# A change to a kernel

A Trainium2 kernel in raw Bass for eight cores. Each change is traced through the code before it is run; then its result is given, and at the end why.

## The inputs

From the reference program:

~~~python
kernel_name = 'mk_adj_resnorm_d4_adj_r2_98d504'
~~~

The reference program's inputs, by name, type and shape, before any split over the cores:

~~~text
x: float32 [2048, 512]
adj: float32 [2048, 2048]
L1_gnn_rel_pair_index: int32 [10000, 2]
L1_gnn_Wq: float32 [512, 512]
L1_gnn_bq: float32 [512]
L1_gnn_Wk: float32 [512, 512]
L1_gnn_bk: float32 [512]
L2_gnn_adj_scaling_factor: float32 []
L2_gnn_weight: float32 [512, 512]
L2_gnn_wgt_alpha: float32 []
L2_gnn_act_alpha: float32 []
L2_gnn_act_alpha2: float32 []
L3_gnn_W_q: float32 [512, 512]
L3_gnn_b_q: float32 [512]
L3_gnn_W_k: float32 [512, 512]
L3_gnn_b_k: float32 [512]
L3_gnn_W_v: float32 [512, 512]
L3_gnn_b_v: float32 [512]
~~~

## The kernel

This version passes the check below. Parts that the changes do not touch are left out, as marked.

~~~python
from contextlib import ExitStack
import numpy as np
import concourse.bass as bass
import concourse.mybir as mybir
FP32 = mybir.dt.float32
FP16 = mybir.dt.float16
INT32 = mybir.dt.int32
ALU = mybir.AluOpType
ACT = mybir.ActivationFunctionType
AX = mybir.AxisListType
CORES = 8
P = 128
N = 2048
D = 512
T = N // P
OWN = T // CORES
K4 = D // P
HALF = N // 2
HT = HALF // P
# ... lines 20 to 24 left out
S64 = 64.0
# ... lines 26 to 43 left out
FILLERS = (((7, 0, 1, 0), (7, 1, 2, 1), (7, 2, 3, 2), (7, 3, 4, 3)),
           ((8, 0, 2, 4), (8, 2, 4, 5), (8, 4, 6, 6), (8, 6, 8, 7)),
           ((9, 0, 2, 8), (9, 2, 4, 9), (9, 4, 6, 10), (9, 6, 8, 11), (9, 8, 10, 12)),
           ((10, 0, 2, 13), (10, 2, 6, 14)))
T_BANKS, CI_BANK = (4, 5), 2
# ... lines 49 to 55 stand in the diff
SCORES_AT = (5, 6)
def ds(i, n):
    return bass.ds(i, n)
def wait_apart(eng, semaphore, n, waited):
    eng.wait_ge(semaphore, n)
    eng.sem_inc(waited, 1)
def convolve(pe, mem, m, b, tiles):
    for k in tiles:
        for h in range(2):
            w = mem.big[:, ds(m, 1), (h * T + k) * P:(h * T + k + 1) * P].rearrange("p a b -> p (a b)")
            last = pe.matmul(mem.psum[:, b, :], w, mem.sup[:, k, :], start=(k == 0 and h == 0),
                             stop=(k == T - 1 and h == 1), skip_group_check=True)
# ... lines 68 to 71 left out
def weights_high(act, mem, loaded):
    act.wait_ge(mem.sem("weights_in"), loaded)
    for v, pair in zip(mem.raw, mem.weight_pairs):
        act.activation(pair[:, 0], v, ACT.Copy, scale=S64).then_inc(mem.sem("weights_high"), 1)
# ... lines 76 to 81 left out
class Memory:
# ... lines 83 to 86 left out
        self.psum = ctx.enter_context(nc.psum_tensor("psum", [P, 8, 512], FP32))
# ... lines 88 to 103 left out
    def clear_sems(self):
        self.nc.clear_and_free_semaphores(list(self.sems.values()))
# ... lines 106 to 125 left out
def structured(nc, mem, a, x2_dram, rows_dram, out, flag, out_stored, CT, CHUNKS):
    mem.at = mem.at_first
    SLOTS_CHOSEN = (CT - OWN) * P
    OTHERS = T - OWN
    CHUNK = CT * P // CHUNKS
    CJ = CHUNK // P
    scores_at = SCORES_AT[:CHUNKS - 1]
    psum, ident, carve, col = mem.psum, mem.ident, mem.carve, mem.col
    def S(name):
        return mem.sem(f"slots{CT}_{name}")
# ... lines 136 to 162 left out
    ones = carve(72704, [P], FP16)
    node_of = carve(72960, [CT - OWN], FP32).bitcast(INT32)
    d_sel, d_turned = carve(73056, [CT], FP32), carve(73120, [P], FP32)[0:CT, :]
# ... lines 166 to 170 left out
    rows = [carve(57344 + 4 * CT * P * i, [CT * P], FP32) for i in range(OWN)]
    h3buf = [carve(74752 + 2048 * b, [D], FP32) for b in range(2)]
    smask = [carve(at, [CHUNK], FP16) for at in (78848, 70656, 71680)]
    after = pair_b.rearrange("p k h d -> p (k h d)")
# ... lines 175 to 189 left out
    wv_raw, wv = late(18432, [K4, D], FP32), late(26624, [2, K4, D], FP16)
    bv_raw, bv = late(34816, [D], FP32)[0:1, :], late(49152, [2, D], FP16)[0:1]
    att = [late(36864 + 2048 * i, [D], FP32) for i in range(OWN)]
    att_pair = [late(40960 + 2048 * i, [2, D], FP16) for i in range(OWN)]
    attT = [late(45056 + 2048 * i, [2 * K4, P], FP16) for i in range(OWN)]
    a_diag, r, d64, y_scale, e, dz = (col(T) for _ in range(6))
    row_sum, count, beta, miss, f_col = (col(T) for _ in range(5))
    alpha, newton, asym, lone = e, f_col, dz, a_diag
    deg = col()
    stats, mv, ve, g = col(6), col(2), col(), col()
# ... lines 200 to 208 left out
    ci, tops = y_scale[:, 0:2], e[:, 1:1 + CHUNKS * OWN]
    top_early, bias_early, bias_last, top = (dz[:, OWN * i:OWN * (i + 1)] for i in range(4))
# ... lines 211 to 241 left out
    def bank_free(s):
        if s >= THIRD:
            m = s - THIRD
            return ("h_made", T - 1 + m) if m < 2 else ("h3_made", m - 1)
# ... lines 246 to 248 left out
            users = [b for b in range(HT)] + [bank(n) for n in range(SECOND)]
            until = HT + s if s < SECOND else T
            return "w_made", max(n + 1 for n in range(until) if users[n] == bank(s))
        return "h_made", s - 3 - SECOND + 1
    def b_turned(t, k):
        return B[:, k, t * P:(t + 1) * P] if t < OWN else bT[t % 2][:, k, :]
    z_bank = (4, 5)
    UNITS = [(i, c) for i in range(OWN) for c in range(CHUNKS - 1)] + [(i, CHUNKS - 1) for i in range(OWN)]
    EARLY = OWN * (CHUNKS - 1)
    free_first, free_last = CT % 2, (CT - 1) % 2
    pT_bank, last_pv_bank, attT_bank = (2, free_first), (free_last, 3), (4, free_first, 5, free_last)
    jump_marks = []
    def jump_ahead(eng):
        jump_marks.append((eng, eng.mark_branch_hint_location()))
    with nc.Block() as block:
        @block.sync
        def _(sp):
# ... lines 266 to 305 left out
            sp.dma_start(wv_raw, a["W_vT"].rearrange("(k p) d -> p k d", p=P)).then_inc(S("wv_in"), 16)
            sp.dma_start(bv_raw, a["b_v"]).then_inc(S("bv_in"), 16)
            for i in range(OWN):
                sp.wait_ge(S("out_made"), i + 1)
                sp.dma_start(out[i * P:(i + 1) * P, :], att[i]).then_inc(out_stored, 16)
        @block.gpsimd
        def _(pool):
            jump_ahead(pool)
            step = [0]
            def chained(ins):
                step[0] += 1
                ins.then_inc(S("pool_chain"), 1)
                pool.wait_ge(S("pool_chain"), step[0])
# ... lines 319 to 349 left out
            for m in range(T):
                pool.wait_ge(S("aggr"), m + 1)
# ... lines 352 to 354 left out
                if m == CHOICE_AT - 1:
# ... lines 356 to 358 left out
                    pool.memset(ones, 1.0).then_inc(S("choice_setup"), 1)
# ... lines 360 to 385 left out
            for m in range(CT + OWN):
                pool.wait_ge(S("aggr"), T + m + 1)
# ... lines 388 to 393 left out
        def _(act):
# ... lines 395 to 407 left out
            def v1_high(k):
                act.wait_ge(S(f"x_in{k % 8}"), 16 * (k // 8 + 1))
                act.wait_ge(S("dz"), k + 1)
                act.activation(v1[:, k, 0, :], x[:, k, :], ACT.Copy, scale=dz[:, k:k + 1]).then_inc(S("v1_high"), 1)
# ... lines 412 to 427 left out
            act.activation(minus_quarter, quarter, ACT.Copy, scale=-1.0).then_inc(S("quarter"), 1)
# ... lines 429 to 441 left out
            def support(m):
# ... lines 443 to 445 left out
                act.activation(sbuf, psum[:, 6 + m % 2, :], ACT.Relu, scale=c_sup).then_inc(S("s_a"), 1)
            def v3_high(m):
                act.wait_ge(S("s_c"), m + 1)
                act.activation(v3[:, m, 0, :], sbuf, ACT.Copy, scale=d64[:, m:m + 1]).then_inc(S("v3_high"), 1)
            def weight_high(n, half):
                act.wait_ge(S("raw3_in"), 16 * (n + 1))
                part = slice(2 * half, 2 * half + 2)
                act.activation((wk, wq)[n][:, 0, part], raw3[:, part], ACT.Copy, scale=S64).then_inc(S("w3_high"), 1)
# ... lines 454 to 490 left out
            def x3_high(m):
                act.wait_ge(S("x3_made"), m + 1)
                act.activation(x3[:, m, 0, :], h3buf[m % 2], ACT.Copy).then_inc(S("x3_high"), 1)
# ... lines 494 to 503 left out
            def numerators(n):
# ... lines 505 to 508 left out
                act.activation(part, part, ACT.Exp, bias=bias, scale=1.0 / ZS,
                               accum_out=totals[:, CHUNKS * i + c:CHUNKS * i + c + 1]).then_inc(S("exp"), 1)
                act.wait_ge(S("exp"), n + 1)
                act.activation(p_pair[i][:, 0, c * CHUNK:(c + 1) * CHUNK], part, ACT.Copy).then_inc(S("p_high"), 1)
            x3_high(0)
            for m in range(OWN, CT):
# ... lines 515 to 525 left out
                turned(m + 1, 0)
                xT_out(m - 1)
                turned(m + 1, 1)
                if m == CT - 2:
                    act.wait_ge(S("rows_made"), OWN * OWN)
# ... lines 531 to 537 stand in the diff
                    act.activation(bv[:, 0, :], bv_raw, ACT.Copy, scale=S64).then_inc(S("bv_high"), 1)
            x3_high(CT - 1)
            xT_out(CT - 1)
            for n in range(EARLY, len(UNITS)):
                numerators(n)
            act.wait_ge(S("below"), 1)
            act.activation(weight, below, ACT.Exp, scale=1.0 / ZS).then_inc(S("weight"), 1)
            def attended_early(i):
                act.wait_ge(S("pv_early"), i + 1)
                act.wait_ge(S("scales"), 1)
                act.activation(att[i], psum[:, 6 + i, :], ACT.Copy, scale=early_scale[:, i:i + 1])\
                    .then_inc(S("att_early"), 1)
            def att_high(i):
                act.wait_ge(S("att"), i + 1)
                act.activation(att_pair[i][:, 0, :], att[i], ACT.Copy).then_inc(S("att_high"), 1)
            def attT_out(i, h):
                n = 2 * i + h
                act.wait_ge(S("attT_psum"), n + 1)
                act.activation(attT[i][:, K4 * h:K4 * (h + 1), :], mem.bank16(attT_bank[n])[:, 0:K4, :], ACT.Copy)\
                    .then_inc(S("attT"), 1)
# ... lines 558 to 564 left out
        def _(dve):
            jump_ahead(dve)
            step = [0]
            def chained(ins):
                step[0] += 1
                ins.then_inc(S("dve_chain"), 1)
                dve.wait_ge(S("dve_chain"), step[0])
            def b_rows(k):
# ... lines 573 to 575 left out
                dve.tensor_scalar(B[:, k, k * P:N], stage[k % SLOTS][:, k * P:N], 0.0, 0.0, ALU.not_equal, ALU.add,
                                  accum_out=count[:, k:k + 1]).then_inc(S("B_made"), 1)
# ... lines 578 to 591 left out
            def first_out(i):
# ... lines 593 to 597 left out
                if i in fillers:
                    n, end = fillers[i]
# ... lines 600 to 609 left out
            def weight_mean():
# ... lines 611 to 614 left out
                dve.bn_aggr(wmv, wstats).then_inc(S("w_part_mean"), 1)
# ... lines 616 to 648 left out
            def symmetric(i):
                for n in (CHECK + 2 * unit_of[i], CHECK + 2 * unit_of[i] + 1):
                    dve.wait_ge(S(f"rows_in{n % SLOTS}"), landed(n))
                dve.scalar_tensor_tensor(turned_slot(i), turned_slot(i), 1.0, plain_slot(i), ALU.mult, ALU.not_equal,
                                         accum_out=asym[:, i:i + 1]).then_inc(S("asym"), 1)
            def scaled(i):
                if i == 0:
                    dve.wait_ge(S("r_row"), 16)
                dve.scalar_tensor_tensor(plain_slot(i), plain_slot(i), r[:, i:i + 1], r_row[:, i * P:N], ALU.mult,
                                         ALU.mult, accum_out=rho_sum[:, i:i + 1]).then_inc(S("rho"), 1)
# ... lines 659 to 695 left out
            def moments(buf, made, n):
                dve.wait_ge(S(made), n + 1)
                chained(dve.bn_stats(stats, buf))
                dve.bn_aggr(mv, stats).then_inc(S("aggr"), 1)
# ... lines 700 to 747 left out
            def choice(b):
                if b:
                    dve.wait_ge(S("d_slots"), b)
                for n in range(BATCH * b, min(BATCH * (b + 1), OTHERS)):
                    end = min(SLOTS_CHOSEN, P * (n + 1))
# ... lines 753 to 755 left out
            def slot_scales():
# ... lines 757 to 760 left out
                dve.tensor_copy(d_sel[:, 0:OWN], d64[:, 0:OWN]).then_inc(S("d_sel"), 1)
                dve.wait_ge(S("d_sel"), 1)
# ... lines 763 to 767 left out
            def verdict():
                dve.wait_ge(S("miss"), T)
                chained(dve.tensor_scalar(good, d64, S64 * 0.9999, None, ALU.is_lt))
                chained(dve.tensor_scalar(lone, lone, LONE, None, ALU.is_lt))
                chained(dve.tensor_tensor(good, good, lone, ALU.max))
                chained(dve.tensor_tensor(count, count, rho_sum, ALU.subtract))
                chained(dve.tensor_tensor(count, count, count, ALU.mult))
                chained(dve.tensor_scalar(count, count, 0.25, None, ALU.is_lt))
                chained(dve.tensor_tensor(good, good, count, ALU.mult))
                chained(dve.tensor_scalar(asym, asym, 0.5, None, ALU.is_lt))
                chained(dve.tensor_tensor(good, good, asym, ALU.mult))
                chained(dve.tensor_scalar(miss, miss, MISS, None, ALU.is_le))
                chained(dve.tensor_tensor(good, good, miss, ALU.mult))
                chained(dve.tensor_scalar(miss, d64, 0.99, None, ALU.is_gt))
                chained(dve.tensor_tensor(good, good, miss, ALU.mult))
                chained(dve.tensor_scalar(miss, d64, 2.0 * S64, None, ALU.is_lt))
                chained(dve.tensor_tensor(good, good, miss, ALU.mult))
                chained(dve.tensor_tensor(wtmp[0], r_act, r_act, ALU.mult))
                chained(dve.tensor_scalar(wtmp[0], wtmp[0], 35.0, None, ALU.is_le))
                chained(dve.tensor_scalar(good, good, wtmp[0], fits_all, ALU.mult, ALU.mult))
                chained(dve.reduce_sum(good_rows, good, axis=AX.X))
# ... lines 789 to 795 left out
            def weight_low(n, half):
                dve.wait_ge(S("w3_high"), 2 * n + half + 1)
# ... lines 798 to 843 left out
            def x3_made(m):
                h = h3buf[m % 2]
# ... lines 846 to 852 left out
                dve.scalar_tensor_tensor(h, psum[:, bank(THIRD + m), :], f_sel[:, m:m + 1],
                                         x[:, m, :], ALU.mult, ALU.add)\
                    .then_inc(S("h3_made"), 1)
                moments(h, "h3_made", m)
                if m == 0:
                    compared(OWN + 1)
                if m == 1:
                    x3_low(0)
# ... lines 861 to 866 stand in the diff
                dve.wait_ge(S("x3_high"), m + 1)
                dve.tensor_tensor(x3[:, m, 1, :], h3buf[m % 2], x3[:, m, 0, :], ALU.subtract).then_inc(S("x3_low"), 1)
            def low_of(pair, high, low, n):
                dve.wait_ge(S(high), n + 1)
                dve.tensor_tensor(pair[:, 1, n, :], tmp[n % 2], pair[:, 0, n, :], ALU.subtract).then_inc(S(low), 1)
# ... lines 872 to 881 left out
            def t_out():
# ... lines 883 to 892 left out
                dve.tensor_scalar(ci, psum[:, CI_BANK, 0:OWN], SCALE, None, ALU.mult).then_inc(S("ci"), 1)
                dve.wait_ge(S("ci"), 1)
# ... lines 895 to 898 left out
            def masked(c, i):
                dve.wait_ge(S("rows_made"), OWN * CT if c == CHUNKS - 1 else OWN * (c + 1) * CJ)
                chained(dve.tensor_scalar(smask[c // (CHUNKS - 1) * (i + 1)], rows[i][:, c * CHUNK:(c + 1) * CHUNK], 0.0,
                                          ZS * MASKED, ALU.is_equal, ALU.mult))
            def scored(c, i):
                n = c * OWN + i
                part = rows[i][:, c * CHUNK:(c + 1) * CHUNK]
                dve.wait_ge(S("z"), n + 1)
                dve.scalar_tensor_tensor(part, psum[:, z_bank[i], 0:CHUNK], ci[:, i:i + 1], part, ALU.add, ALU.mult)\
                    .then_inc(S("scored"), 1)
                dve.wait_ge(S("scored"), n + 1)
                dve.tensor_tensor_reduce(out=part, in0=part, in1=smask[c // (CHUNKS - 1) * (i + 1)], scale=1.0,
# ... lines 911 to 916 stand in the diff
            def p_low(n):
                i, c = UNITS[n]
                part = slice(c * CHUNK, (c + 1) * CHUNK)
                dve.wait_ge(S("p_high"), n + 1)
                dve.tensor_tensor(p_pair[i][:, 1, part], rows[i][:, part], p_pair[i][:, 0, part], ALU.subtract)\
                    .then_inc(S("p_low"), 1)
            def pT_out(n):
                i, c = UNITS[n]
                dve.wait_ge(S("pT_psum"), n + 1)
                dve.tensor_copy(pT[i][:, :, CJ * c:CJ * (c + 1), :].rearrange("p h j c -> p h (j c)"),
                                mem.bank16(pT_bank[n % 2])[:, 0:2 * CJ, :].rearrange("p (h j) c -> p h (j c)", h=2))\
                    .then_inc(S("pT_made"), 1)
            x3_made(0)
            for m in range(1, CT):
# ... lines 931 to 933 left out
                    for t in range(OWN + 1):
                        own_rows(t)
                    bias_pair()
                    weight_low(1, 0)
                    weight_low(1, 1)
# ... lines 939 to 950 stand in the diff
                        masked(c, i)
                        scored(c, i)
                        if c == CHUNKS - 2:
                            chained(dve.tensor_reduce(top_early[:, i:i + 1], tops[:, CHUNKS * i:CHUNKS * (i + 1) - 1],
                                                      axis=AX.X, op=ALU.max))
                            bias_of(bias_early[:, i:i + 1], top_early[:, i:i + 1])
                if m == CT - 2:
                    for n in range(EARLY):
                        p_low(n)
                    for i in range(OWN):
# ... lines 961 to 975 stand in the diff
            p_low(EARLY)
            chained(dve.tensor_tensor(top, top_early, top_last, ALU.max))
            chained(dve.tensor_tensor(below[:, 0:OWN], top_early, top, ALU.subtract))
            dve.tensor_tensor(below[:, OWN:2 * OWN], top_last, top, ALU.subtract).then_inc(S("below"), 1)
            pT_out(EARLY)
            p_low(EARLY + 1)
            chained(dve.tensor_reduce(part_total, total_parts[:, :, 0:CHUNKS - 1], axis=AX.X, op=ALU.add))
            dve.wait_ge(S("weight"), 1)
            chained(dve.tensor_tensor(part_total, part_total, weight[:, 0:OWN], ALU.mult))
            chained(dve.tensor_tensor(total, total_parts[:, :, CHUNKS - 1], weight[:, OWN:2 * OWN], ALU.mult))
# ... lines 986 to 990 left out
            def attended(i):
# ... lines 992 to 995 left out
                dve.scalar_tensor_tensor(att[i], psum[:, last_pv_bank[i], :], last_scale[:, i:i + 1], att[i], ALU.mult,
                                         ALU.add).then_inc(S("att"), 1)
            def own_x3(i):
                chained(dve.tensor_tensor(h3buf[i], x3[:, i, 0, :], x3[:, i, 1, :], ALU.add))
                dve.tensor_scalar(h3buf[i], h3buf[i], S64, None, ALU.mult).then_inc(S("own_x3"), 1)
            def att_low(i):
                dve.wait_ge(S("att"), i + 1)
# ... lines 1003 to 1017 stand in the diff
            own_x3(0)
            att_low(0)
            chained(dve.tensor_scalar(top_good, top, 0.9 * ZS * MASKED, None, ALU.is_gt))
            chained(dve.tensor_tensor(good_all, top_good[:, 0:1], top_good[:, 1:2], ALU.mult))
# ... lines 1022 to 1030 left out
        def _(pe):
# ... lines 1032 to 1037 left out
            def filler(n, i, first, end, till):
                if first == 0:
                    pe.wait_ge(*((S("part_sum"), n) if n else (S("r_turned"), 1)))
                for k in range(first, end):
                    for h in range(2):
                        last = pe.matmul(psum[:, RESIDENT, :], B[:, k, i * P:(i + 1) * P], v1[:, k, h, :],
                                         start=(k == 0 and h == 0), stop=(k == till - 1 and h == 1),
                                         skip_group_check=True)
                if end == till:
                    last.then_inc(S("part_psum"), 1)
            def first_block():
                pe.wait_ge(S("B_made"), 1)
                for h in range(2):
                    pe.wait_ge(S(("v1_high", "v1_low")[h]), 1)
                    for j in range(RESIDENT):
                        pe.matmul(psum[:, j, :], B[:, 0, j * P:(j + 1) * P], v1[:, 0, h, :], start=(h == 0), stop=False,
                                  skip_group_check=True)
            for k in range(T):
# ... lines 1056 to 1058 left out
                for j in range(RESIDENT if k else 0):
                    for h in range(2):
                        last = pe.matmul(psum[:, j, :], B[:, k, j * P:(j + 1) * P], v1[:, k, h, :],
                                         start=(k == 0 and h == 0), stop=(k == T - 1 and h == 1),
                                         skip_group_check=True)
# ... lines 1064 to 1069 left out
            def product(s, i, v, ready, tiles, done, first=0):
# ... lines 1071 to 1073 left out
                for k in tiles:
                    if ready:
                        pe.wait_ge(S(ready), k + 1)
                    for h in range(2):
                        last = pe.matmul(psum[:, bank(s), :], B[:, k, i * P:(i + 1) * P], v[:, k, h, :],
                                         start=(k == first and h == 0), stop=(k == T - 1 and h == 1),
                                         skip_group_check=True)
# ... lines 1081 to 1083 left out
            for i in range(RESIDENT, T):
                first = fillers[i][1] if i in fillers else 0
# ... lines 1086 to 1124 left out
            def d_slots(b):
                pe.wait_ge(S("one_hot"), b + 1)
                pe.wait_ge(S("d_parts"), 1)
                for n in range(BATCH * b, min(BATCH * (b + 1), OTHERS)):
                    for t in range(min(n + 1, CT - OWN)):
                        last = pe.matmul(psum[:, 3, 4 * t:4 * t + 4], one_hot[n % BATCH][:, t * P:(t + 1) * P],
                                         d_parts[:, OWN + n, :], start=(n == t == 0), stop=(n == OTHERS - 1),
                                         skip_group_check=True)
                last.then_inc(S("d_slots"), 1)
            def d_turn():
                pe.wait_ge(S("d_sel"), 1)
                pe.wait_ge(S("ident_f"), 2)
                pe.matmul(psum[0:CT, 3, 0:P], d_sel, ident_f2, start=True, stop=True).then_inc(S("d_sel_turned"), 1)
# ... lines 1138 to 1154 left out
            def third(t, tiles, ready=None):
# ... lines 1156 to 1160 left out
                for k in tiles:
                    if ready:
                        pe.wait_ge(S(ready), k + 1)
                    for h in range(2):
                        last = pe.matmul(psum[:, bank(THIRD + t), :], b_turned(t, k), v3[:, k, h, :],
                                         start=(k == 0 and h == 0), stop=(k == T - 1 and h == 1),
                                         skip_group_check=True)
# ... lines 1168 to 1200 left out
            PARTS = ((0, 0), (0, 1), (1, 0))
            def q_own():
# ... lines 1203 to 1205 left out
                for n in range(K4):
                    for part, other in PARTS:
                        for k in range(K4):
                            last = pe.matmul(psum[:, 4 + n // 2, n % 2 * 256:n % 2 * 256 + 256],
                                             wq[:, part, k, n * P:(n + 1) * P], xT[:, other * K4 + k, 0:OWN * P],
                                             start=((part, other, k) == (0, 0, 0)), stop=((part, k) == (1, K4 - 1)))
                    last.then_inc(S("q_psum"), 1)
            def t_own():
                pe.wait_ge(S("q_low"), K4)
                for n in range(K4):
                    for part, other in PARTS:
                        for k in range(K4):
                            last = pe.matmul(psum[:, T_BANKS[n // 2], n % 2 * 256:n % 2 * 256 + 256],
                                             wk[:, part, k, n * P:(n + 1) * P], q_pair[:, other, k, :],
                                             start=((part, other, k) == (0, 0, 0)), stop=((part, k) == (1, K4 - 1)))
                    last.then_inc(S("t_psum"), 1)
                pe.wait_ge(S("bias_pair"), 1)
                for i in range(OWN):
                    for part, other in PARTS:
                        for k in range(K4):
                            last = pe.matmul(psum[:, CI_BANK, i:i + 1], q_pair[:, part, k, i * P:(i + 1) * P],
                                             b_k_pair[:, other, k:k + 1], start=((part, other, k) == (0, 0, 0)),
                                             stop=((part, k) == (1, K4 - 1)))
                last.then_inc(S("ci_psum"), 1)
            def scores(c, i, first, end):
                pe.wait_ge(S("xT_made"), end)
                n = c * OWN + i
                if n >= 2:
                    pe.wait_ge(S("scored"), n - 1)
                else:
                    pe.wait_ge(S("t_low"), K4)
                    pe.wait_ge(S("ci"), 1)
                for part, other in PARTS:
                    for k in range(K4):
                        last = pe.matmul(psum[:, z_bank[i], first * P - c * CHUNK:end * P - c * CHUNK],
                                         t_pair[:, part, k, i * P:(i + 1) * P],
# ... lines 1242 to 1249 stand in the diff
                if n >= 2:
                    pe.wait_ge(S("pT_made"), n - 1)
                elif n == 1:
                    pe.wait_ge(S("h3_made"), CT - 1)
                for h in range(2):
                    for j in range(CJ):
                        last = pe.transpose(mem.bank16(pT_bank[n % 2])[:, CJ * h + j, :],
                                            p_pair[i][:, h, (CJ * c + j) * P:(CJ * c + j + 1) * P], ident[:])
                last.then_inc(S("pT_psum"), 1)
            def weigh(n, half=None):
# ... lines 1260 to 1262 left out
                tiles = range(CJ * c, CJ * (c + 1))
                for j in tiles if half is None else (tiles[:CJ // 2], tiles[CJ // 2:])[half]:
                    for part, other in PARTS:
                        last = pe.matmul(psum[:, 6 + i if early else last_pv_bank[i], :], pT[i][:, part, j, :],
                                         x3[:, j, other, :], start=(part == other == 0 and j in (0, CT - CJ)),
# ... lines 1268 to 1312 left out
            pe.wait_ge(S("h3_made"), CT)
# ... lines 1314 to 1324 left out
            def values(i, parts):
                if parts[0] == (0, 0):
                    for h in range(2):
                        pe.matmul(psum[:, 6 + i, :], ones[0:1, :], bv[:, h, :], start=(h == 0), stop=False,
                                  skip_group_check=True)
                for part, other in parts:
                    pe.wait_ge(S("attT"), 2 * i + part + 1)
                    for k in range(K4):
# ... lines 1333 to 1338 stand in the diff
            turn_attended(0, 0)
            turn_attended(0, 1)
            values(0, PARTS[:2])
            turn_attended(1, 0)
            values(0, PARTS[2:])
            turn_attended(1, 1)
            pe.wait_ge(S("good"), 1)
# ... lines 1346 to 1352 stand in the diff
    u = carve(0, [2, T, D], FP16)
    rows = [carve(32768 + 8192 * b, [2, HALF], FP32) for b in range(2)]
    rows0 = [carve(8192 * b, [2, HALF], FP32) for b in range(4)]
    rows2 = rows + [rows0[1], rows0[3]]
    rows2_in = ["rows_in0", "rows_in1", "rows0_in1", "rows0_in3"]
# ... lines 1358 to 1368 left out
    stats, mv, rs1 = col(6), col(2), col()
# ... lines 1370 to 1382 left out
    with nc.Block() as block:
        @block.sync
        def _(sp):
            sp.dma_start(mem.scal[:], a["scalars"]).then_inc(S("scalars_in"), 16)
            def load_first(k, b4):
# ... lines 1388 to 1392 left out
                sp.dma_start(rows[b][:, 1, :], a["adjT"][r, HALF:N]).then_inc(S(f"rows_in{b}"), 16)
                sp.dma_start(rows[b][:, 0, :], a["adj"][r, HALF:N]).then_inc(S(f"rows_in{b}"), 16)
# ... lines 1395 to 1428 left out
        def _(pool):
# ... lines 1430 to 1463 left out
            for m in range(0, T):
                wait_apart(pool, S("aggr1"), m + 1, S("waited_pool"))
                pool.tensor_scalar(deg[0], mv[:, 1:2], EPS, None, ALU.add).then_inc(S("ve1"), 1)
# ... lines 1467 to 1469 left out
        def _(act):
            def m_high(k, b, src, n):
                act.wait_ge(S("m_sum"), n)
                act.wait_ge(S("m_free"), n)
                act.activation(mpair[b][:, 0, :], src[:, 0, :], ACT.Copy, scale=S64).then_inc(S("m_high"), 1)
            def z_high(k, b, n, xn):
                act.wait_ge(S(f"x_in{b}"), xn)
                act.wait_ge(S("m_free"), n)
                act.activation(zpair[b][:, 0, :], xbuf[b], ACT.Copy, scale=dz[:, ds(k, 1)]).then_inc(S("z_high"), 1)
            def rows_first(k, b4):
# ... lines 1480 to 1482 left out
                act.activation(rows[b][:, 0, :], rows[b][:, 0, :], ACT.Copy, scale=SUMS,
                               accum_out=sum_a[:, c]).then_inc(S("sums_at"), 1)
                act.wait_ge(S(f"rows0_in{b4}"), (k - b4) * 8 + 32)
                act.activation(regions(0, 0, k), blocks(rows0[b4][:, 1, :]), ACT.Copy, scale=S64).then_inc(S("t_high"), 1)
# ... lines 1487 to 1497 left out
            def u_high(half):
                def one(j):
                    if j < HT - 1:
                        act.wait_ge(S("sweep_done"), half * (HT - 1) + j + 1)
                    else:
                        act.wait_ge(S("m_free"), (half + 1) * T + 2)
                    act.activation(u[:, 0, HT * half + j, :], psum[:, j, :], ACT.Copy,
                                   scale=dm[:, HT * half + j:HT * half + j + 1]).then_inc(S("u_high"), 1)
# ... lines 1506 to 1508 left out
            def t_high(k, b4):
                act.wait_ge(S(rows2_in[b4]), rows2_count(k, b4))
                act.activation(regions(0, 1, k), blocks(rows2[b4][:, 1, :]), ACT.Copy, scale=S64).then_inc(S("t_high"), 1)
# ... lines 1512 to 1528 left out
        def _(dve):
# ... lines 1530 to 1535 left out
            def chained(ins):
                step[0] += 1
                ins.then_inc(S("w_chain"), 1)
                dve.wait_ge(S("w_chain"), step[0])
# ... lines 1540 to 1573 left out
            def m_rows(k, b, r, n, diag, accum):
                if accum:
                    dve.scalar_tensor_tensor(r[:, 0, :], r[:, 0, :], 1.0, r[:, 1, :], ALU.mult, ALU.add,
                                             accum_out=sum_m[:, ds(k, 1)]).then_inc(S("sum_m"), 1)
# ... lines 1578 to 1663 left out
            def normed(m, b):
# ... lines 1665 to 1672 left out
                dve.bn_stats(stats, hbuf).then_inc(S("stats1"), 1)
                wait_apart(dve, S("stats1"), n, S("waited_dve"))
                dve.bn_aggr(mv, stats).then_inc(S("aggr1"), 1)
                dve.wait_ge(S("rstd1"), n)
                dve.wait_ge(S(f"x1_kept{b}"), (m - b) * 8 + 16)
                dve.tensor_scalar(x1buf[b], hbuf, mv[:, 0:1], rs1, ALU.subtract, ALU.mult).then_inc(S("x1_made"), 1)
# ... lines 1679 to 1682 left out
        def _(pe):
# ... lines 1684 to 1707 left out
            def au(m, b, first=False):
                pe.wait_ge(S("au_free"), m + 1)
                for k in range(T):
# ... lines 1711 to 1724 left out
                    last = pe.matmul(psum[:, b, :], low, u[:, 0, k, :], start=False, stop=(k == T - 1),
                                     skip_group_check=True)
# ... lines 1727 to 1732 left out
def relation_attention(nc, mem, a, x1_dram, x2_dram, r_act, c_sup):
    big, psum, ident, S, carve = mem.big, mem.psum, mem.ident, mem.sem, mem.carve
# ... lines 1735 to 1755 left out
    rows = carve(0, [N], FP32)
    top, total, inv, stats, mv, ve, rstd = (mem.relation_cols[:, i:j] for i, j in
                                            ((0, 1), (1, 2), (2, 3), (3, 9), (9, 11), (11, 12), (12, 13)))
    EDGE, MASKS, HEAD, AFTER = 2, 2 + 3 * ET, 8 + 3 * ET, 8 + 3 * ET + 9 * HEADS
# ... lines 1760 to 1764 left out
    with nc.Block() as block:
        @block.sync
        def _(sp):
# ... lines 1768 to 1789 left out
            for k in range(0, T):
                sp.wait_ge(S("turn"), k * 3 + END)
                sp.dma_start(rows, a["adjT"][ds(k * P, P), :]).then_inc(S("relation_rows"), 16)
# ... lines 1793 to 1798 left out
        def _(pool):
            for i in range(0, T):
                wait_apart(pool, S("turn"), at(i, AFTER + 6), S("waited_pool"))
                pool.tensor_scalar(ve, mv[:, 1:2], EPS, None, ALU.add).then_inc(S("turn"), 1)
# ... lines 1803 to 1805 left out
        def _(act):
# ... lines 1807 to 1815 left out
            for i in range(0, T):
                for h in range(HEADS):
                    act.wait_ge(S("turn"), at(i, HEAD + 9 * h + 5))
                    act.activation(score, score, ACT.Exp, bias=top, accum_out=total).then_inc(S("turn"), 1)
# ... lines 1820 to 1824 left out
            for k in range(0, T):
                act.wait_ge(S("turn"), k * 3 + (END + 1))
                act.activation(big[:, :, ds(k * P, P)], rows.rearrange("p (a b) -> p a b", b=P), ACT.Copy,
                               scale=S64).then_inc(S("turn"), 1)
            weights_high(act, mem, 48)
        @block.vector
        def _(dve):
# ... lines 1832 to 1847 left out
            for i in range(0, T):
# ... lines 1849 to 1862 left out
                dve.tensor_scalar(masked, masked, 1.0, 3.0e38, ALU.is_equal, ALU.mult).then_inc(S("turn"), 1)
                dve.wait_ge(S("turn"), at(i, MASKS + 3))
                dve.tensor_scalar(masked, masked, 3.0e38, None, ALU.subtract).then_inc(S("turn"), 1)
# ... lines 1866 to 1870 left out
                for h in range(HEADS):
                    first = HEAD + 9 * h
                    dve.wait_ge(S("turn"), at(i, first + 1))
                    dve.tensor_tensor(score, psum[:, 0:4, :].rearrange("p a b -> p (a b)"), related, ALU.mult)\
                        .then_inc(S("turn"), 1)
                    dve.wait_ge(S("turn"), at(i, first + 2))
                    dve.tensor_tensor(score, score, masked, ALU.add).then_inc(S("turn"), 1)
                    dve.wait_ge(S("turn"), at(i, first + 3))
                    dve.tensor_reduce(inv, score, axis=AX.X, op=ALU.max).then_inc(S("turn"), 1)
                    dve.wait_ge(S("turn"), at(i, first + 4))
                    dve.tensor_scalar(top, inv, -1.0, None, ALU.mult).then_inc(S("turn"), 1)
                    dve.wait_ge(S("turn"), at(i, first + 6))
                    dve.reciprocal(inv, total).then_inc(S("turn"), 1)
                    dve.wait_ge(S("turn"), at(i, first + 7))
                    dve.tensor_scalar(ve, inv, 1.0 / HEADS, None, ALU.mult).then_inc(S("turn"), 1)
                    dve.wait_ge(S("turn"), at(i, first + 8))
# ... lines 1887 to 1894 left out
                dve.bn_stats(stats, hbuf).then_inc(S("turn"), 1)
                wait_apart(dve, S("turn"), at(i, AFTER + 5), S("waited_dve"))
                dve.bn_aggr(mv, stats).then_inc(S("turn"), 1)
                dve.wait_ge(S("turn"), at(i, AFTER + 8))
                dve.tensor_scalar(x2buf, hbuf, mv[:, 0:1], rstd, ALU.subtract, ALU.mult).then_inc(S("turn"), 1)
# ... lines 1900 to 1921 left out
        def _(pe):
# ... lines 1923 to 1940 left out
            for i in range(0, T):
                def count(e, start=False, stop=False):
# ... lines 1943 to 1981 left out
def attention(nc, mem, a, x2_dram, out):
    big, psum, ident, S, carve = mem.big, mem.psum, mem.ident, mem.sem, mem.carve
# ... lines 1984 to 1988 left out
    wv = carve(57344, [2, K4, D], FP16)
# ... lines 1990 to 1996 left out
    bv = carve(77824, [D], FP32)
    rows = [carve(32768 + 8192 * b, [N], FP32) for b in range(2)]
    mask = carve(49152, [N], FP16)
# ... lines 2000 to 2006 left out
    ci, ci_part = col(T), col(T)
    biases64 = col(2 * K4)
    bqk_sum = col()
    stats, mv, ve, rstd = col(6), col(2), col(), col()
    top, bias, total, inv = col(2), col(2), col(2), col(2)
# ... lines 2012 to 2019 left out
    with nc.Block() as block:
# ... lines 2021 to 2053 left out
        def _(act):
# ... lines 2055 to 2088 left out
            def numerators(i, b, parts=1):
                act.wait_ge(S("bias"), i + 1)
                act.activation(rows[b], rows[b], ACT.Exp, bias=bias[:, b:b + 1], scale=1.0 / ZS,
                               accum_out=total[:, b:b + 1]).then_inc(S("exp"), 1)
                act.wait_ge(S("exp"), i + 1)
                act.wait_ge(S("pT_l"), i * 2 + 2)
                for h in range(parts):
                    half = slice(h * N // parts, (h + 1) * N // parts)
# ... lines 2097 to 2115 left out
        def _(dve):
# ... lines 2117 to 2139 left out
            def row_constant(m):
                dve.scalar_tensor_tensor(psum[:, 5, :], x3[:, ds(m, 1), :].rearrange("p a b -> p (a b)"),
                                         SCALE / (S64 * S64), psum[:, 3, :], ALU.mult, ALU.mult,
                                         accum_out=ci_part[:, ds(m, 1)]).then_inc(S("ci"), 1)
# ... lines 2144 to 2204 left out
            dve.tensor_scalar(ci, ci_part, c0, None, ALU.add).then_inc(S("ci"), 1)
            dve.wait_ge(S("ci"), T + 1)
            def scored(i, b):
                dve.wait_ge(S(f"adj_in{b}"), (i - b) * 8 + 16)
                for h in range(2):
                    dve.wait_ge(S("z"), i * 2 + (h + 1))
                    part = rows[b][:, h * HALF:(h + 1) * HALF]
                    dve.scalar_tensor_tensor(part, psum[:, 2 * h:2 * h + 2, :].rearrange("p a b -> p (a b)"),
                                             ci[:, ds(i, 1)], part, ALU.add, ALU.mult).then_inc(S("scored"), 1)
            def maximum(i, b):
                dve.wait_ge(S("scored"), i * 2 + 2)
                dve.tensor_scalar(mask, rows[b], 0.0, ZS * MASKED, ALU.is_equal, ALU.mult).then_inc(S("mask"), 1)
# ... lines 2217 to 2461 left out
~~~

## The check

Each version is built for the chip and then run in the instruction-level simulator with its race detector on. The run must end, and the outputs must be finite and agree with the reference within bounds. A version can fail by a data race, a semaphore race, a deadlock, NaN or inf, wrong values, a read of memory that it has not written, or a refusal by the build. The simulator fills memory that was never written with NaN and refuses most reads of bytes that still belong to an earlier tile. The race detector takes semaphore waits and drains, with what follows from them, as order. Queue order serves between TensorE's matmuls and transposes, except in the row-tile case below; on another engine it does not order a compute instruction's write after an earlier compute instruction's read, whatever the distance. It also counts as data races, when nothing orders them, two engines on one PSUM bank and 32-partition quadrant, reads included; two matmuls from different row tiles of one tiling mode into one bank and quadrant; and two Pool instructions in which different Q7 cores both read or both write the same 16 partitions, the cores being counted from each operand's start partition. A wait on an engine's compute instruction covers its earlier compute instructions. Most reads of SBUF or PSUM bytes last written under another tensor's name are refused, padding included.

## Change 1, to the kernel above

~~~diff
--- before.py
+++ after.py
@@ -49,7 +49,8 @@
 CHECK_UNITS = tuple((n,) for n in range(12)) + ((12, 13), (14, 15))
 CHECKS_FIRST = {10: 0, 11: 1, 13: 2}
 WEIGHTS_AT = 12
-VERDICT_AT = 4
+VERDICT_AT = 3
+VALUES_AT = 4
 CHOICE_AT = 11
 Q_AT = 2
 T_AT = 3
@@ -531,7 +532,7 @@
                     act.wait_ge(S("p3_done"), OWN)
                     for n in range(EARLY):
                         numerators(n)
-                if m == CT - 1:
+                if m == VALUES_AT:
                     act.wait_ge(S("wv_in"), 16)
                     act.activation(wv[:, 0], wv_raw, ACT.Copy, scale=S64).then_inc(S("wv_high"), 1)
                     act.wait_ge(S("bv_in"), 16)
@@ -861,6 +862,7 @@
                 if m == CT - 1:
                     for n in range(2, EARLY):
                         pT_out(n)
+                    scored_first(0)
                 dve.wait_ge(S("rstd"), T + m + 1)
                 dve.tensor_scalar(h, h, mv[:, 0:1], g, ALU.subtract, ALU.mult).then_inc(S("x3_made"), 1)
             def x3_low(m):
@@ -911,6 +913,34 @@
                                          scalar=-3.0e38, op0=ALU.add, op1=ALU.max,
                                          accum_out=tops[:, CHUNKS * i + c:CHUNKS * i + c + 1]).then_inc(S("tops"), 1)
                 dve.wait_ge(S("tops"), n + 1)
+            def scored_part(i, first, end, z, top):
+                part = rows[i][:, first * P:end * P]
+                mask = smask[i + 1][:, (first - CT + CJ) * P:(end - CT + CJ) * P]
+                dve.wait_ge(S(z[0]), z[1])
+                dve.scalar_tensor_tensor(part, psum[:, z_bank[i], (first - CT + CJ) * P:(end - CT + CJ) * P], ci[:, i:i + 1],
+                                         part, ALU.add, ALU.mult).then_inc(S("scored_parts"), 1)
+                parts_scored[0] += 1
+                dve.wait_ge(S("scored_parts"), parts_scored[0])
+                return dve.tensor_tensor_reduce(out=part, in0=part, in1=mask, scale=1.0, scalar=-3.0e38, op0=ALU.add,
+                                                op1=ALU.max, accum_out=top)
+            parts_scored = [0]
+            top_first, top_end = d_sel[:, 0:OWN], d_sel[:, OWN:2 * OWN]
+            def scored_first(i):
+                chained(scored_part(i, CT - CJ, CT - 1, ("z_first", i + 1), top_first[:, i:i + 1]))
+            def scored_end(i):
+                n = (CHUNKS - 1) * OWN + i
+                chained(scored_part(i, CT - 1, CT, ("z", n + 1), top_end[:, i:i + 1]))
+                dve.tensor_tensor(tops[:, CHUNKS * i + CHUNKS - 1:CHUNKS * (i + 1)], top_first[:, i:i + 1],
+                                  top_end[:, i:i + 1], ALU.max).then_inc(S("tops"), 1)
+                dve.wait_ge(S("tops"), n + 1)
+            def value_weights_low():
+                dve.wait_ge(S("wv_high"), 1)
+                dve.scalar_tensor_tensor(wv[:, 1].rearrange("p a b -> p (a b)"), wv_raw.rearrange("p a b -> p (a b)"),
+                                         S64, wv[:, 0].rearrange("p a b -> p (a b)"), ALU.mult, ALU.subtract)\
+                    .then_inc(S("wv_low"), 1)
+                dve.wait_ge(S("bv_high"), 1)
+                dve.scalar_tensor_tensor(bv[:, 1, :], bv_raw, S64, bv[:, 0, :], ALU.mult, ALU.subtract)\
+                    .then_inc(S("bv_low"), 1)
             def bias_of(bias, largest):
                 dve.tensor_scalar(bias, largest, -1.0 / ZS, float(np.log(PSCALE)), ALU.mult, ALU.add)\
                     .then_inc(S("bias"), 1)
@@ -939,12 +969,14 @@
                 if OWN <= m < CT - 1:
                     own_rows(m + 1)
                 compared(m + 3)
-                if m == VERDICT_AT:
-                    verdict()
                 if m == Q_AT:
                     q_out()
                 if m == T_AT:
                     t_out()
+                if m == VERDICT_AT:
+                    verdict()
+                if m == VALUES_AT:
+                    value_weights_low()
                 if m in scores_at:
                     c = scores_at.index(m)
                     for i in range(OWN):
@@ -961,15 +993,10 @@
                         masked(CHUNKS - 1, i)
                     pT_out(0)
                     pT_out(1)
-            dve.wait_ge(S("wv_high"), 1)
-            dve.scalar_tensor_tensor(wv[:, 1].rearrange("p a b -> p (a b)"), wv_raw.rearrange("p a b -> p (a b)"),
-                                     S64, wv[:, 0].rearrange("p a b -> p (a b)"), ALU.mult, ALU.subtract)\
-                .then_inc(S("wv_low"), 1)
-            dve.wait_ge(S("bv_high"), 1)
-            dve.scalar_tensor_tensor(bv[:, 1, :], bv_raw, S64, bv[:, 0, :], ALU.mult, ALU.subtract)\
-                .then_inc(S("bv_low"), 1)
+            for i in range(1, OWN):
+                scored_first(i)
             for i in range(OWN):
-                scored(CHUNKS - 1, i)
+                scored_end(i)
                 bias_of(bias_last[:, i:i + 1], tops[:, CHUNKS * i + CHUNKS - 1:CHUNKS * (i + 1)])
             top_last = tops.rearrange("p (i c) -> p c i", c=CHUNKS)[:, CHUNKS - 1, :]
             total_parts = totals.rearrange("p (i c) -> p i c", c=CHUNKS)
@@ -1003,15 +1030,19 @@
                 dve.wait_ge(S("att_high"), i + 1)
                 dve.tensor_tensor(att_pair[i][:, 1, :], att[i], att_pair[i][:, 0, :], ALU.subtract)\
                     .then_inc(S("att_low"), 1)
+            end_stats = count[:, 0:12]
             def finished(i):
-                dve.wait_ge(S("values"), i + 1)
                 dve.wait_ge(S("own_x3"), i + 1)
                 dve.wait_ge(S("att_low"), i + 1)
-                dve.scalar_tensor_tensor(att[i], psum[:, 6 + i, :], 0.0, h3buf[i], ALU.max, ALU.add)\
-                    .then_inc(S("h4_made"), 1)
-                dve.wait_ge(S("h4_made"), i + 1)
-                chained(dve.bn_stats(stats, att[i]))
-                dve.bn_aggr(mv, stats).then_inc(S("aggr"), 1)
+                for b in range(2):
+                    half = slice(D // 2 * b, D // 2 * (b + 1))
+                    dve.wait_ge(S("values"), 2 * i + b + 1 if i == OWN - 1 else 2 * i + 2)
+                    dve.scalar_tensor_tensor(att[i][:, half], psum[:, 6 + i, half], 0.0, h3buf[i][:, half], ALU.max,
+                                             ALU.add).then_inc(S("h4_made"), 1)
+                    dve.wait_ge(S("h4_made"), 2 * i + b + 1)
+                    last = dve.bn_stats(end_stats[:, 6 * b:6 * b + 6], att[i][:, half])
+                chained(last)
+                dve.bn_aggr(mv, end_stats).then_inc(S("aggr"), 1)
                 dve.wait_ge(S("rstd"), T + CT + i + 1)
                 dve.tensor_scalar(att[i], att[i], mv[:, 0:1], g, ALU.subtract, ALU.mult).then_inc(S("out_made"), 1)
             attended(0)
@@ -1242,8 +1273,7 @@
                                          xT[:, other * K4 + k, first * P:end * P],
                                          start=((part, other, k) == (0, 0, 0)), stop=((part, k) == (1, K4 - 1)),
                                          skip_group_check=True)
-                if end == CJ * (c + 1):
-                    last.then_inc(S("z"), 1)
+                last.then_inc(S("z" if end == CJ * (c + 1) else "z_first"), 1)
             def turn_p(n):
                 i, c = UNITS[n]
                 pe.wait_ge(S("p_low"), n + 1)
@@ -1333,6 +1363,18 @@
                         last = pe.matmul(psum[:, 6 + i, :], attT[i][:, part * K4 + k, :], wv[:, other, k, :],
                                          start=False, stop=((part, k) == (1, K4 - 1)), skip_group_check=True)
                 if part == 1:
+                    last.then_inc(S("values"), 2)
+            def last_values(i):
+                for h in range(2):
+                    pe.matmul(psum[:, 6 + i, :], ones[0:1, :], bv[:, h, :], start=(h == 0), stop=False,
+                              skip_group_check=True)
+                for b in range(2):
+                    half = slice(D // 2 * b, D // 2 * (b + 1))
+                    for part, other in PARTS:
+                        pe.wait_ge(S("attT"), 2 * i + part + 1)
+                        for k in range(K4):
+                            last = pe.matmul(psum[:, 6 + i, half], attT[i][:, part * K4 + k, :], wv[:, other, k, half],
+                                             start=False, stop=((part, k) == (1, K4 - 1)), skip_group_check=True)
                     last.then_inc(S("values"), 1)
             pe.wait_ge(S("wv_low"), 1)
             pe.wait_ge(S("bv_low"), 1)
@@ -1346,7 +1388,7 @@
             pe.wait_ge(S("pT_made"), len(UNITS))
             pe.matmul(psum[0:1, 2, 0:1], good_all, mem.mean_matrix[:, 0:1], start=True, stop=True)\
                 .then_inc(S("good_sum"), 1)
-            values(1, PARTS)
+            last_values(1)
     return jump_marks
 def propagation(nc, mem, a, x1_dram):
     big, psum, ident, S, carve = mem.big, mem.psum, mem.ident, mem.sem, mem.carve
~~~

### Trace

1. Hunks in order.
- Constants: `VERDICT_AT` goes from 4 to 3; `VALUES_AT = 4` is new.
- ACT: the conversion of `wv` and `bv` moves from `m == CT - 1` to `m == VALUES_AT`.
- `x3_made(CT - 1)`: `scored_first(0)` is added before the wait on `rstd`.
- DVE helpers: `scored_part`, `scored_first`, `scored_end` touch `z_bank` = banks 4 and 5, `rows`, `smask`, `d_sel`, `tops`, semaphores `z_first`, `z`, `scored_parts`. `value_weights_low` is the old block as a function.
- DVE loop: `verdict()` moves, and `value_weights_low()` runs at m = 4.
- DVE tail: the last chunk is scored in two pieces per row.
- `finished`: two halves of 256 columns, `end_stats = count[:, 0:12]`, new counts on `values` and `h4_made`.
- PE `scores`: the incomplete piece now increments `z_first`.
- PE `values`: increments by 2; the new `last_values` increments by 1 per half; the last call becomes `last_values(1)`.

2. Constants: T = 2048 // 128 = 16, OWN = 16 // 8 = 2, D = 512, K4 = 4. `PARTS = ((0, 0), (0, 1), (1, 0))`. Conversions at m = 4: ACT waits for `wv_in` at 16, writes `wv[:, 0]`, increments `wv_high`; DVE waits for `wv_high` at 1 and writes `wv[:, 1]`. The same holds for `bv`. The operands are SBUF and legal. Whether the bytes of these `late` views are free by then rests on the waits of the sync queue and on lines left out; these are not guessed at.

3. `verdict()` at m = 3 now runs after `compared(6)` rather than `compared(7)`. It waits for `miss` at T = 16. What increments `miss`, and in which call, is left out, so a deadlock there is neither shown nor excluded. The change also places it after `q_out` and `t_out`. Its operands are unchanged.

4. New names. `top_first` and `top_end` are `d_sel[:, 0:2]` and `d_sel[:, 2:4]`. `d_sel` has CT columns, and CT exceeds 4 since score steps at 5 and 6 exist. Each column is written by the `accum_out` of `tensor_tensor_reduce` before `scored_end` reads it. The write of `top_first` is followed by `chained`, and so is that of `top_end`. `d_sel` was last read on PE by `d_turn`, much earlier, and that matmul increments `d_sel_turned`; the waiter is left out. `end_stats` lies in `count`, 16 columns wide, and every use of `count` printed after `verdict` is gone. Twelve columns fit.

5. Does `scored` still feed its waiters? `scored_part` increments `scored_parts` instead. PE waits `pe.wait_ge(S("scored"), n - 1)`. With CHUNKS = 3, for example, the last chunk has n = 4 and 5, so PE wants 3 and 4, and the earlier chunks give 4 increments. That is met. The `tops` count remains one per row and chunk: `scored_end` increments it once and waits for n + 1.

6. Order of the split scores on bank 4. `scored_first(0)` waits for `z_first` at 1, then reads `psum[:, 4, ...]`. PE's completing piece for i = 0 waits `xT_made` at CT, which needs tile CT - 1 of x3. That tile is normalised only after `scored_first(0)` in the same `x3_made(CT - 1)`, and `scored_first` ends in `chained`. The read is therefore finished before `x3_made` is incremented, so bank 4 is closed.

7. The same question for bank 5. `scored_first(1)` runs after the loop and waits for `z_first` at 2. PE's completing piece for i = 1 writes other columns of bank 5. Its printed waits are `xT_made` at CT and `scored` at 4. Neither names `scored_parts`. The increment of `x3_made` precedes `scored_first(1)` on DVE, so its chain through ACT and PE does not carry that read. Whether the left-out lines around the calls add a wait cannot be seen. On the printed lines this is a probable second conflict.

8. Counts on `values`. `values(0, PARTS[:2])` ends with part 0 and increments nothing; `values(0, PARTS[2:])` ends with part 1 and adds 2. `last_values(1)` adds 1 after b = 0, giving 3, and 1 after b = 1, giving 4. `finished(0)` waits for 2 in both trips. `finished(1)` has i == OWN - 1, so it waits for 2·1 + 0 + 1 = 3, then 4. Counts agree; no wait is starved.

9. What is in flight when `values` is 3? PE has finished the matmuls into `psum[:, 7, 0:256]` and goes straight on to b = 1:
`last = pe.matmul(psum[:, 6 + i, half], ...)` with half = 256:512, still bank 6 + 1 = 7. Its only waits are `attT` at 3 and 4, already met in b = 0. There are 3 × 4 = 12 of these matmuls.

10. DVE meanwhile passes `dve.wait_ge(S("values"), 3)` and runs `dve.scalar_tensor_tensor(att[i][:, half], psum[:, 6 + i, half], ...)` over 128 partitions of `psum[:, 7, 0:256]`. The bank is 2 KiB, 512 fp32, so both halves are one bank, and all four quadrants are shared. Disjoint columns do not help: the Trainium skill's page "PSUM — Partial Sum Buffer" says two engines on the same bank and quadrant collide at any address, and that disjoint columns of the bank still raised the error.

11. Could anything order the two? PE would need a wait on `h4_made`, and `last_values` prints none. DVE would need `values` at 4 before the first read, and it takes 3. The DVE read is ordered after the b = 0 matmuls only; against the b = 1 matmuls it is free on every schedule. This is a fault.

12. Accumulation bits in `last_values`: the bias matmul with h = 0 has `start` over the whole 512 columns, and everything later has `start=False`, so both halves accumulate properly. The values would be correct apart from the collision. The new `bn_stats` calls write columns 0:6 and 6:12, each after a wait on `h4_made`; the second is chained, covering the first. `bn_aggr` reads 12 columns, two groups of equal size.

13. Weighing: the conflict on bank 7 is in printed lines and unordered on every schedule; that on bank 5 is likely and of the same kind, and met earlier. A deadlock through `miss` or reuse of the `late` bytes rests on unseen lines. The forecast is a data race in the form of a PSUM bank conflict between PE and DVE.

Verdict before the run: it fails with a data race (chance of passing: 4 in 100).

### Result

The version failed with a data race.

~~~text
PsumBankConflict: PSUM bank conflict (core 0): PE WRITE(psum) and the earlier DVE READ(psum) both use PSUM bank 5, partitions 0-31, and nothing orders them: the earlier instruction is DVE instruction #456 and engine PE is only synchronized with DVE instructions through #455.
Prior Instruction I-1985 : DVE TensorScalarPtr wait:S[slots8_z_first]>=2 out=[dt.float32@arena_set+15872:[[19968, 128], [1, 384]]] in=[dt.float32@psum_set+2560:[[4096, 128], [1, 384]], dt.float32@small_set+64:[[260, 128], [1, 1]], dt.float32@arena_set+15872:[[19968, 128], [1, 384]]] op0=AluOpType.add reverse0=False op1=AluOpType.mult reverse1=False apply_transpose=False is_tensor_scalar_addr=False is_scalar_tensor_tensor=True is_tensor_tensor_scan=False negate_second_output=False  update:S[slots8_scored_parts]++1
Current Instruction I-4237 :  PE Matmult wait:S[slots8_scored]>=2 out=[dt.float32@psum_set+2944:[[4096, 128], [1, 128]]] in=[dt.float16@big_set+50048:[[65536, 128], [1, 128]], dt.float16@arena_set+26752:[[39936, 128], [1, 128]]] start_tensor_calc=True stop_tensor_calc=False tile_size=(128, 128) tile_position=(0, 0) 
~~~

## Trying a fix

Step 7 found it: DVE #456, `scored_first(1)`, reads bank 5; PE's I-4237 writes columns 384:512 there, waiting only for `scored` at 2. PE's completing piece must wait for `scored_parts`, which follows the read. Steps 9 to 11 show bank 7's twin; its second half needs another bank.

~~~diff
--- before.py
+++ after.py
@@ -259,4 +259,5 @@
     free_first, free_last = CT % 2, (CT - 1) % 2
     pT_bank, last_pv_bank, attT_bank = (2, free_first), (free_last, 3), (4, free_first, 5, free_last)
+    values_bank = ((6, 6), (7, last_pv_bank[1]))
     jump_marks = []
     def jump_ahead(eng):
@@ -1038,6 +1039,6 @@
                     half = slice(D // 2 * b, D // 2 * (b + 1))
                     dve.wait_ge(S("values"), 2 * i + b + 1 if i == OWN - 1 else 2 * i + 2)
-                    dve.scalar_tensor_tensor(att[i][:, half], psum[:, 6 + i, half], 0.0, h3buf[i][:, half], ALU.max,
-                                             ALU.add).then_inc(S("h4_made"), 1)
+                    dve.scalar_tensor_tensor(att[i][:, half], psum[:, values_bank[i][b], half], 0.0,
+                                             h3buf[i][:, half], ALU.max, ALU.add).then_inc(S("h4_made"), 1)
                     dve.wait_ge(S("h4_made"), 2 * i + b + 1)
                     last = dve.bn_stats(end_stats[:, 6 * b:6 * b + 6], att[i][:, half])
@@ -1261,4 +1262,6 @@
             def scores(c, i, first, end):
                 pe.wait_ge(S("xT_made"), end)
+                if end == CT:
+                    pe.wait_ge(S("scored_parts"), i + 1)
                 n = c * OWN + i
                 if n >= 2:
@@ -1366,13 +1369,14 @@
                     last.then_inc(S("values"), 2)
             def last_values(i):
-                for h in range(2):
-                    pe.matmul(psum[:, 6 + i, :], ones[0:1, :], bv[:, h, :], start=(h == 0), stop=False,
-                              skip_group_check=True)
                 for b in range(2):
                     half = slice(D // 2 * b, D // 2 * (b + 1))
+                    for h in range(2):
+                        pe.matmul(psum[:, values_bank[i][b], half], ones[0:1, :], bv[:, h, half], start=(h == 0),
+                                  stop=False, skip_group_check=True)
                     for part, other in PARTS:
                         pe.wait_ge(S("attT"), 2 * i + part + 1)
                         for k in range(K4):
-                            last = pe.matmul(psum[:, 6 + i, half], attT[i][:, part * K4 + k, :], wv[:, other, k, half],
+                            last = pe.matmul(psum[:, values_bank[i][b], half], attT[i][:, part * K4 + k, :],
+                                             wv[:, other, k, half],
                                              start=False, stop=((part, k) == (1, K4 - 1)), skip_group_check=True)
                     last.then_inc(S("values"), 1)
~~~

`scored_parts` reaches 1 and 2 after the first-piece reads, and those need only `z_first`, so the new wait should not starve. The second value half goes to bank 3, whose last printed reader, `attended(1)`, comes before the `attT` counts PE takes; a separate `start` opens its group. The risks are a left-out user of bank 3, the unseen order of the `scores` calls, and a hidden waiter on `scored`. A pass is more likely than not. Chance of passing: 77 in 100.

The patched version passed the check.

The pass confirms both cures together, neither tested alone; the patched version was not run on a chip. For i = 1 the wait gives up the overlap of the finishing piece with the first-piece read; for i = 0 it adds nothing, since step 6's order already sufficed. "waiting only for `scored` at 2" is false: PE also waits for `xT_made` at 8. "those need only `z_first`" is false: `scored_first(1)` also follows the DVE loop. Bank 3 rested partly on left-out lines.

## Why change 1 failed

The rule is the check's own: two engines on one PSUM bank and 32-partition quadrant need an order, whichever columns they touch. Before the change, `scored` read each bank once per chunk, after `z`, which marked the finishing piece, so no matmul of that chunk was left to meet the read. `finished` likewise waited for `values` after a row's last matmul.

A chip would be harmed when the accesses overlap in time: the Trainium skill's PSUM page gives `PSUM_COLLISION` even at disjoint columns, and mostly wrong data for the reader (not run).

The trace in hindsight. Step 7 found the reported pair and step 13 said it was "met earlier"; its main weight went to the bank 7 conflict of steps 9 to 11, which the failing run did not reach.

Step 5's example "CHUNKS = 3" is consistent in itself but is not the run's case: the 384 columns read are (CJ - 1) · 128, so with CT = 8 the run has CJ = 4 and CHUNKS = 2, waits at 1 and 2, and 2 increments. Its conclusion holds. Step 7 carried the example over as fact: its "`scored` at 4" is false, and the wait is at 2. Step 4's "score steps at 5 and 6 exist" is wrong here: `SCORES_AT[:1]` keeps only 5; CT is 8.

The failing run settles the left-out-lines doubt of step 7: no hidden wait orders the pair. The overlap on bank 7 is absent from the patched version, whose second half uses bank 3. Step 3's open question about a deadlock on `miss` is settled by the pass, and step 2's about the `late` bytes as far as the check sees.

To carry over. When one engine's read of a PSUM bank is moved ahead of matmuls into that bank, check that a wait, or a chain of waits, orders the read and those matmuls, by bank and quadrant rather than by columns; otherwise move one of them to another bank.
